# A change to a kernel

A Trainium2 kernel in raw Bass. Each change is traced through the code before it is run; then its result is given, and at the end why.

## The inputs

From the reference program:

~~~python
kernel_name = 'mk_decoder_preln_d1_seqx_r4_34af18'
~~~

The reference program's inputs, by name, type and shape:

~~~text
x: float32 [4, 512, 512]
ctx_1024: float32 [4, 512, 256]
L0_attn_Wq: float32 [512, 512]
L0_attn_bq: float32 [512]
L0_attn_Wk: float32 [512, 64]
L0_attn_bk: float32 [64]
L0_attn_Wv: float32 [512, 64]
L0_attn_bv: float32 [64]
L0_attn_Wo: float32 [512, 512]
L0_attn_bo: float32 [512]
L0_xattn_in_proj_w: float32 [512, 256]
L0_xattn_conv_w: float32 [512, 1, 4]
L0_xattn_conv_b: float32 [512]
L0_xattn_x_proj_w: float32 [48, 512]
L0_xattn_dt_proj_w: float32 [512, 16]
L0_xattn_dt_proj_b: float32 [512]
L0_xattn_A_log: float32 [512, 16]
L0_xattn_D: float32 [512]
L0_ffn_router_weight: float32 [16, 512]
L0_ffn_e_bias: float32 [16]
L0_ffn_w_up: float32 [16, 512, 256]
L0_ffn_w_down: float32 [16, 256, 512]
L0_ffn_shared_up: float32 [512, 1024]
L0_ffn_shared_down: float32 [1024, 512]
~~~

## The kernel

This version passes the check below. Parts that the changes do not touch are left out, as marked.

~~~python
import math
import concourse.bass as bass
from concourse import mybir
from contextlib import ExitStack
F32 = mybir.dt.float32
BF16 = mybir.dt.bfloat16
I32 = mybir.dt.int32
U32 = mybir.dt.uint32
ALU = mybir.AluOpType
ACT = mybir.ActivationFunctionType
AX = mybir.AxisListType
P = 128
B, T, D = 4, 512, 512
DC = 256
H, KV, DH = 16, 2, 32
N, R, TAPS = 16, 16, 4
NT = T // P
KD = D // P
KC = DC // P
STEPS = B * H
# ... lines 21 to 35 left out
        self.sem = ctx.enter_context(nc.semaphore(name))
# ... lines 37 to 49 left out
        self.sem = ctx.enter_context(nc.semaphore(name))
        self.step, self.count = step, 0
    def tick(self, n):
        assert n == self.count, (n, self.count)
        self.count += 1
        return self.step
    def upto(self, n):
        return (n + 1) * self.step
class Room:
    def __init__(self, flat, first=0):
# ... lines 60 to 70 left out
def project(nc, d, keep, ctx):
    sb = Room(keep["low"], keep["scan_end"])
    def signal(name, step=1):
        return Signal(nc, ctx, "a_" + name, step)
# ... lines 75 to 104 left out
    stats = sb([P, NT, 6])
    mean_var = sb([P, NT, 2])
    rstd = sb([P, NT])
    bank = [keep["ps"][:, i, :] for i in range(8)]
    four = range(4)
    LAST = B - 1
    KVD = KV * DH
    def x_rows(b):
        return keep["attn"][:, b, :].rearrange("p (t c) -> p t c", t=NT)
# ... lines 114 to 129 left out
    s_x = keep["s_x"]
# ... lines 131 to 150 left out
    def sync(sp):
# ... lines 152 to 154 left out
        def load_x(b):
            sp.dma_start(x_rows(b), d["x"][b, :, :].rearrange("(t p) c -> p t c", p=P)).then_inc(s_x[b].sem, s_x[b].tick(0))
# ... lines 157 to 216 left out
        for n, (s, c, first) in enumerate(((0, 0, 0), (1, 0, 0), (0, R, R), (1, R, R + N))):
# ... lines 218 to 272 left out
        def query(b, m, first=0, end=KD):
# ... lines 274 to 343 left out
    def scalar(act):
        act.wait_ge(s_const.sem, s_const.upto(5))
        act.activation(warm[:, :], eps[:, 0:1], ACT.Sqrt)
        def deviation(b, first=0, end=NT):
# ... lines 348 to 366 left out
                act.activation(keep["acc"][:, b, l * D:(l + 1) * D], skip_bank(b, l)[:, :], ACT.Copy).then_inc(act_du.sem, act_du.tick(4 * b + l))
# ... lines 368 to 384 left out
        for b in range(B):
            for j in four:
# ... lines 387 to 391 left out
                act.activation(xp[:, j, TAPS - 1:], bank[j][:, :], ACT.Copy).then_inc(act_xp.sem, act_xp.tick(4 * b + j))
# ... lines 393 to 395 left out
            for k in four:
                act.wait_ge(pe_xt.sem, pe_xt.upto(4 * b + k))
                act.activation(x_n_t(b, k), bank[4 + k][:, :], ACT.Copy).then_inc(act_xt.sem, act_xt.tick(4 * b + k))
# ... lines 399 to 406 left out
            if b == 0:
                act.wait_ge(s_wq.sem, s_wq.upto(1))
                act.activation(bq[:, :], bq[:, :], ACT.Copy, scale=DH ** -0.5).then_inc(act_bq_alog.sem, act_bq_alog.tick(0))
# ... lines 410 to 425 left out
    def vector(dve):
        def moments(b, first=0, end=NT):
            if b == 0:
                dve.wait_ge(s_x0[first // 2].sem, s_x0[first // 2].upto(0))
            else:
                dve.wait_ge(s_x[b].sem, s_x[b].upto(0))
            for t in range(first, end):
                if b > 0:
                    dve.wait_ge(dve_xn.sem, dve_xn.upto(4 * (b - 1) + 3))
                dve.bn_stats(stats[:, t, :], x_rows(b)[:, t, :]).then_inc(dve_st.sem, dve_st.tick(4 * b + t))
            for t in range(first, end):
                dve.wait_ge(dve_st.sem, dve_st.upto(4 * b + t))
                settle(dve, s_settle.sem)
                dve.bn_aggr(mean_var[:, t, :], stats[:, t, :]).then_inc(dve_ag.sem, dve_ag.tick(4 * b + t))
        def normalize(b, first=0, end=NT):
            dve.wait_ge(act_sd.sem, act_sd.upto(root_at(b, first)))
            dve.reciprocal(rstd[:, first:end], rstd[:, first:end]).then_inc(dve_rstd.sem, dve_rstd.tick(root_at(b, first)))
            dve.wait_ge(dve_rstd.sem, dve_rstd.upto(root_at(b, first)))
            for t in range(first, end):
                dve.tensor_scalar(x_rows(b)[:, t, :], x_rows(b)[:, t, :], mean_var[:, t, 0:1], rstd[:, t:t + 1],
                                              ALU.subtract, ALU.mult).then_inc(dve_xn.sem, dve_xn.tick(4 * b + t))
# ... lines 447 to 492 left out
        for b in range(B):
# ... lines 494 to 513 left out
            if b == 0:
                dve.wait_ge(act_bq_alog.sem, act_bq_alog.upto(1))
                dve.tensor_scalar(keep["a_flat"][:, :].rearrange("p (n k) -> p k n", k=KD), a_log[:, :, :], -1.0, None, ALU.mult)
# ... lines 517 to 520 left out
        for l in (2, 3):
            dve.wait_ge(pe_du.sem, pe_du.upto(4 * LAST + l))
            dve.tensor_copy(keep["acc"][:, LAST, l * D:(l + 1) * D], skip_bank(LAST, l)[:, :]).then_inc(dve_skip.sem, dve_skip.tick(l - 2))
# ... lines 524 to 527 left out
UNITS = PAIRS * NT
def mix(nc, d, keep, ctx, first):
    sb = Room(keep["low"], keep["scan_end"])
    def signal(name):
        return Signal(nc, ctx, "b_" + name)
# ... lines 533 to 542 left out
    r_all = sb([P, T])
    cy = [arena[:, 9 * SLOT + 2 * PW:9 * SLOT + 2 * PW + D], sb([P, D])[:, :]]
    bank = [keep["ps"][:, i, :] for i in range(8)]
    sc = keep["ps"][:, 0:2, :]
    da, yb, tb, ob = bank[2:4], bank[4:6], bank[6], bank[7]
    off = [P * j * (j + 1) // 2 for j in range(NT)]
# ... lines 549 to 564 stand in the diff
    for g in range(UNITS + 3):
        if spread_in(g) is not None:
            turn["r", spread_in(g)] = len(turn)
        if 0 <= g - 2 < UNITS:
            for part in range(1 if (g - 2) % NT < 2 else 2):
                turn[g - 2, part] = len(turn)
    def last_turn(unit):
        return turn[unit, 0 if unit % NT < 2 else 1] if unit >= 0 else -1
# ... lines 573 to 594 stand in the diff
            pool.tensor_tensor(du, dt, du, ALU.mult).then_inc(pool_du.sem, pool_du.tick(j))
        def weigh(unit):
            i, k = unit // KD, unit % KD
            if unit == (B - 1) * N * KD:
# ... lines 599 to 601 left out
            if unit >= 4:
                pool.wait_ge(dve_scan.sem, dve_scan.upto(unit - 4))
            pool.tensor_tensor(dbu[:, k, :], keep["du"][i // N][:, k * T:(k + 1) * T], b_all[i % 2][:, :], ALU.mult).then_inc(pool_dbu.sem, pool_dbu.tick(unit))
        def add(n):
            i, t = n // 2, 2 * (n % 2) + 1
            pool.wait_ge(act_cy.sem, act_cy.upto(n))
            if n >= 2:
# ... lines 609 to 619 stand in the diff
        weigh(1)
        for g in range(UNITS + 3):
# ... lines 622 to 624 left out
                add(g - 3)
            if g + 1 < UNITS:
# ... lines 627 to 641 stand in the diff
                if unit >= 1:
                    pe.wait_ge(act_p.sem, act_p.upto(2 * (unit - 1) + x))
                pe.matmul(sc[:, x, n - P:n], ident_bf[:, :], mask[:, :], start=True, stop=False, skip_group_check=True)
            for x in range(2):
                r = (2 * half + x) * DH
                last = pe.matmul(sc[:, x, 0:n], keep["attn"][r:r + DH, b, m * T + j * P:m * T + (j + 1) * P],
                                 k_4[r:r + DH, b, m // 2, 0:n], start=False, stop=True, skip_group_check=True)
            last.then_inc(pe_s.sem, pe_s.tick(unit))
        def turn_prob(unit, part):
            j = unit % NT
            if part == 0:
                pe.wait_ge(act_p.sem, act_p.upto(2 * unit + 1))
            if turn[unit, part] == 0:
                pe.wait_ge(first["dve_skip"].sem, first["dve_skip"].upto(1))
            if turn[unit, part] >= 1:
                pe.wait_ge(act_turn.sem, act_turn.upto(turn[unit, part] - 1))
            for n, x in enumerate(heads_of(unit, part)):
# ... lines 659 to 661 left out
            last.then_inc(pe_turn.sem, pe_turn.tick(turn[unit, part]))
        def weigh_v(unit):
            b, m, half, j = place(unit)
            pe.wait_ge(act_turn.sem, act_turn.upto(last_turn(unit)))
            if unit % 8 == 0 and unit >= 8:
                pe.wait_ge(dve_out.sem, dve_out.upto(unit // 8 - 1))
            for t in range(j + 1):
                for x in range(2):
                    r, at = (2 * half + x) * DH, (x * (j + 1) + t) * P
                    last = pe.matmul(ob[r:r + DH, j * P:(j + 1) * P],
                                     keep["v"][:, b * KV + m // 2, t * DH:(t + 1) * DH], prob_t[unit % 2][:, at:at + P],
                                     start=(t == 0), stop=(t == j))
            last.then_inc(pe_pv.sem, pe_pv.tick(unit))
        def spread(quad):
            pe.wait_ge(dve_rinv.sem, dve_rinv.upto(quad))
            if turn["r", quad] >= 1:
                pe.wait_ge(act_turn.sem, act_turn.upto(turn["r", quad] - 1))
            for j in range(NT):
                for h in range(4):
                    last = pe.matmul(tb[h * DH:(h + 1) * DH, j * P:(j + 1) * P], rinv[:, h, j:j + 1].broadcast_to([P, DH]),
                                     ident[:, :], start=True, stop=True)
            last.then_inc(pe_turn.sem, pe_turn.tick(turn["r", quad]))
        def turn_state(n, which):
            i, t = n // 2, 2 * (n % 2) + which
            if n % 2 == 0 and which == 0:
                pe.wait_ge(dve_scan.sem, dve_scan.upto(4 * i + 3))
            if which == 0 and n >= 1:
                pe.wait_ge(dve_acc.sem, dve_acc.upto(n - 1))
            if which == 0 and n == 0:
                pe.wait_ge(first["act_du"].sem, first["act_du"].upto(4 * (B - 1) + 1))
            if which == 1 and n >= 1:
                pe.wait_ge(act_cy.sem, act_cy.upto(n - 1))
# ... lines 694 to 711 stand in the diff
        for g in range(UNITS):
            late = (g - 3) % NT >= 2
            if 0 <= g - 2 < UNITS and late:
                turn_state(g - 2, 0)
            if 0 <= g - 3 < UNITS:
                weigh_v(g - 3)
            if 0 <= g - 2 < UNITS:
                if not late:
                    turn_state(g - 2, 0)
                if spread_in(g) is not None:
                    spread(spread_in(g))
                else:
                    turn_prob(g - 2, 0)
                turn_state(g - 2, 1)
            if g + 1 < UNITS:
                scores(g + 1)
            if g >= 2 and spread_in(g) is not None:
# ... lines 729 to 753 stand in the diff
            if unit >= 2:
                act.wait_ge(dve_scan.sem, dve_scan.upto(unit - 2))
            act.activation(da[unit % 2][:, :], keep["dt"][i // N][:, k * T:(k + 1) * T], ACT.Exp,
                                       scale=keep["a_flat"][:, unit % (N * KD):unit % (N * KD) + 1]).then_inc(act_da.sem, act_da.tick(unit))
        def exponent(unit, x):
# ... lines 759 to 762 left out
            act.activation(prob[:, x, off[j]:off[j] + n], sc[:, x, 0:n], ACT.Exp, bias=neg_max[unit % 2][:, x:x + 1],
                                      accum_out=row_sum[unit // 8 % 2][:, 2 * half + x, j:j + 1]).then_inc(act_p.sem, act_p.tick(2 * unit + x))
        def turned(unit, part):
            n = (unit % NT + 1) * P
            first, heads = heads_of(unit, part)[0], len(heads_of(unit, part))
            act.wait_ge(pe_turn.sem, pe_turn.upto(turn[unit, part]))
            if part == 0 and unit >= 2:
                act.wait_ge(pe_pv.sem, pe_pv.upto(unit - 2))
            act.activation(prob_t[unit % 2][:, first * n:(first + heads) * n], tb[:, 0:heads * n], ACT.Copy).then_inc(act_turn.sem, act_turn.tick(turn[unit, part]))
        def spread(quad):
            act.wait_ge(pe_turn.sem, pe_turn.upto(turn["r", quad]))
            if quad >= 1:
                act.wait_ge(dve_out.sem, dve_out.upto(quad - 1))
            act.activation(r_all[:, :], tb[:, :], ACT.Copy).then_inc(act_turn.sem, act_turn.tick(turn["r", quad]))
        def weigh_c(n):
            i, t = n // 2, 2 * (n % 2) + 1
            act.wait_ge(pe_y.sem, pe_y.upto(2 * n + 1))
            if n == 0:
                act.wait_ge(s_k.sem, s_k.upto(KEYS - 1))
# ... lines 782 to 787 stand in the diff
        act.wait_ge(first["pe_du"].sem, first["pe_du"].upto(4 * B - 1))
        decay(0)
        decay(1)
        act.wait_ge(s_k.sem, s_k.upto(KEYS - 1))
        act.wait_ge(first["b"].sem, first["b"].upto(B - 1))
        for g in range(UNITS + 3):
            if g < UNITS:
                exponent(g, 0)
                exponent(g, 1)
            if spread_in(g) is not None:
                spread(spread_in(g))
            elif 0 <= g - 2 < UNITS:
                turned(g - 2, 0)
            if g + 1 < UNITS:
                decay(2 * g + 2)
            if 0 <= g - 2 < UNITS:
                weigh_c(g - 2)
                if spread_in(g) is not None:
                    turned(g - 2, 0)
                if (g - 2) % NT >= 2:
# ... lines 808 to 817 stand in the diff
            dve.wait_ge(pe_s.sem, pe_s.upto(unit))
            dve.tensor_reduce(neg_max[unit % 2][:, :], sc[:, :, 0:n], AX.X, ALU.max, negate=True).then_inc(dve_max.sem, dve_max.tick(unit))
        def scan(unit):
            i, k = unit // KD, unit % KD
            dve.wait_ge(act_da.sem, act_da.upto(unit))
            dve.wait_ge(pool_dbu.sem, pool_dbu.upto(unit))
            if k == 0 and i >= 2:
                dve.wait_ge(pe_y.sem, pe_y.upto(4 * (i - 2) + 3))
            dve.tensor_tensor_scan(state[i % 2][:, k, :], da[unit % 2][:, :], dbu[:, k, :], 0.0, ALU.mult, ALU.add).then_inc(dve_scan.sem, dve_scan.tick(unit))
        def weigh_c(n):
            i, t = n // 2, 2 * (n % 2)
            dve.wait_ge(pe_y.sem, pe_y.upto(2 * n))
            if n >= 2:
# ... lines 831 to 841 stand in the diff
                quad = g // 8 - 1
                dve.wait_ge(act_p.sem, act_p.upto(2 * g - 1))
                dve.reciprocal(rinv[:, :, :], row_sum[quad % 2][:, :, :]).then_inc(dve_rinv.sem, dve_rinv.tick(quad))
            if g < UNITS:
                top(g)
                scan(2 * g)
# ... lines 848 to 860 stand in the diff
LATE = 4 * T
class Router:
    def __init__(self, nc, ctx, keep, r, room):
        self.keep, self.r = keep, r
# ... lines 865 to 924 left out
        for out, pattern, first, per_partition in (
                (self.falling, [[-1, E]], E, 0), (self.row_start, [[P, E]], 0, 0), (self.tile_id, [[1, SLOT_TILES]], 0, 0),
                (self.row_id, [[1, P]], 0, 0), (self.tile_row, [[P, SLOT_TILES + 1]], 0, 0),
                (self.token_hi, [[0, 2], [1, B * NT]], 1, 0), (self.token_lo, [[P, 2], [0, B * NT]], 0, 1)):
# ... lines 929 to 1067 left out
def close(nc, d, keep, r):
    ctx = ExitStack()
    with ctx:
        sb = r["room"]
        def signal(name, step=1):
            return Signal(nc, ctx, "c_" + name, step)
        ident, attn = keep["ident"], keep["attn"]
# ... lines 1075 to 1079 left out
        wo = keep["wo"]
# ... lines 1081 to 1083 left out
        r["h_last"] = [attn[:, 0, m * T:(m + 1) * T] for m in range(EARLY)] \
            + [attn[:, 3, (m + 2) * T:(m + 3) * T] for m in range(2)] + [r["late"][:, m * T:(m + 1) * T] for m in range(4)]
        r["s_down_last"] = [attn[:, 1, m * D:(m + 1) * D] for m in range(EARLY)] \
            + [attn[:, 2 + m // 4, m % 4 * D:(m % 4 + 1) * D] for m in range(FK - EARLY)]
# ... lines 1088 to 1091 left out
        x1 = keep["x1"]
        norm_t = x1
        z = [attn[:, b, :].rearrange("p (t c) -> p t c", c=D) for b in range(B)]
        bo = keep["bo"]
# ... lines 1096 to 1099 left out
        stats = [[sb([P, NT, 6]) for s in range(2)] for n in range(2)]
        mean_var = [[sb([P, NT, 2]) for s in range(2)] for n in range(2)]
        rstd = [[sb([P, NT]) for s in range(2)] for n in range(2)]
        bank = [keep["ps"][:, i, :] for i in range(8)]
        first = project(nc, d, keep, ctx)
        scan = mix(nc, d, keep, ctx, first)
        router = Router(nc, ctx, keep, r, [r["w_all"][:, e, :] for e in (7, 13, 0, 1)])
        four, eight = range(4), range(FK)
        LAST = B - 1
        s_wo, s_bo, s_x = keep["s_wo"], keep["s_bo"], keep["s_x"]
        s_up_in = signal("s_up", 16)
        s_keep = signal("keep", 16)
        s_w_r, s_down_in = signal("w_r", 16), [signal(f"s_down{s}", 16) for s in range(2)]
        r["s_late"] = s_down_in[1]
        s_const, s_settle_dve, s_settle_pe = signal("const"), keep["s_settle"], keep["s_settle_pe"]
        pe_wo, pe_zt, pe_nt, pe_lg, pe_lt, pe_up, pe_down = [signal("pe_" + n) for n in ("wo", "zT", "nT", "lg", "lT", "up", "down")]
# ... lines 1116 to 1122 stand in the diff
                return bank[(1, 4, 5, 0)[t]]
            return bank[2 + t % 2 + 4 * (t // 2)] if b > 0 else bank[2 + t % 2]
        routed = tiles(nc, d, keep, ctx, r, bank, dve_base, pool_sq)
        block = ctx.enter_context(nc.Block())
        @block.sync
        def _(sp):
            first["sync"](sp)
            scan["sync"](sp)
# ... lines 1131 to 1142 left out
            sp.wait_ge(s_const.sem, s_const.upto(1))
            sp.dma_start(w_r[:, :, 0:E], d["w_r"].rearrange("(k p) n -> p k n", p=P)).then_inc(s_w_r.sem, s_w_r.tick(0))
            sp.dma_start(router.bias[:, :], d["e_bias"].rearrange("(a n) -> a n", a=1).broadcast_to([P, E])).then_inc(router.s_bias, 16)
# ... lines 1146 to 1154 stand in the diff
            sp.wait_ge(s_keep.sem, s_keep.upto(B - 1))
            sp.wait_ge(pe_nt.sem, pe_nt.upto(4 * LAST + 3))
# ... lines 1157 to 1180 left out
        def _(pool):
            first["gpsimd"](pool)
# ... lines 1183 to 1193 stand in the diff
            router.constants(pool)
            def square(b):
                for m in eight:
                    pool.wait_ge(act_relu.sem, act_relu.upto(FK * b + m))
                    pool.tensor_tensor(hidden(b, m), hidden(b, m), hidden(b, m), ALU.mult).then_inc(pool_sq.sem, pool_sq.tick(FK * b + m))
# ... lines 1199 to 1202 left out
            for i in range(2):
                pool.indirect_dma_start(out=r["x_first"][:, i, :], out_offset=None, in_=d["norm_rows"],
                                        in_offset=bass.IndirectOffsetOnAxis(ap=r["token_i"][:, i:i + 1], axis=0)).then_inc(r["s_x"][i], 16)
# ... lines 1206 to 1208 left out
            routed["gpsimd"](pool)
        @block.tensor
# ... lines 1211 to 1225 stand in the diff
                    if 4 * b + l >= 2:
                        pe.wait_ge(dve_g.sem, dve_g.upto(4 * b + l - 2))
# ... lines 1228 to 1251 left out
            def up(b, first, end):
                for m in range(first, end):
                    n = FK * b + m
# ... lines 1255 to 1261 stand in the diff
            def down(b, t):
                out = down_bank(b, t)
                if b == 0 and t >= 2:
                    pe.wait_ge(dve_base.sem, dve_base.upto(t - 2))
                elif b == 1:
# ... lines 1267 to 1269 left out
                for m in eight:
                    if t == 0:
                        pe.wait_ge(pool_sq.sem, pool_sq.upto(FK * b + m))
                    last = pe.matmul(out[:, :], hidden(b, m)[:, t * P:(t + 1) * P], weights(b, m), start=(m == 0), stop=(m == FK - 1))
                last.then_inc(pe_down.sem, pe_down.tick(4 * b + t))
            def down_by_part(b):
                pe.wait_ge(s_down_in[1].sem, s_down_in[1].upto(FK - 1))
                pe.wait_ge(dve_base.sem, dve_base.upto(4 * b - 1))
                for m in eight:
                    pe.wait_ge(pool_sq.sem, pool_sq.upto(FK * b + m))
# ... lines 1280 to 1287 left out
            def turn_first():
                pe.wait_ge(act_relu.sem, act_relu.upto(FK * B - 1))
                pe.wait_ge(r["s_x"][0], 16)
# ... lines 1291 to 1293 left out
            def down_first_parts(b):
                pe.wait_ge(r["s_routed"], 1)
                pe.wait_ge(pool_sq.sem, pool_sq.upto(FK * b + EARLY - 1))
                for t in four:
                    if t == NT - 1:
                        pe.wait_ge(act_first.sem, act_first.upto(0))
# ... lines 1300 to 1316 stand in the diff
            up(0, 0, 2)
            turn_logits(0)
# ... lines 1319 to 1326 left out
            up(0, 6, 7)
            turn_n(1, 2)
# ... lines 1329 to 1335 stand in the diff
            turn_z(3, 0)
            down(0, 1)
# ... lines 1338 to 1363 left out
        def _(act):
            first["scalar"](act)
            scan["scalar"](act)
# ... lines 1367 to 1377 left out
            def turned(b, first):
                act.wait_ge(dve_x2.sem, dve_x2.upto(4 * b + 3))
                for k in (first, first + 1):
                    act.wait_ge(pe_nt.sem, pe_nt.upto(4 * b + k))
                    act.activation(norm_t[b][:, k, :], bank[6 + k % 2][:, :], ACT.Copy).then_inc(act_nt.sem, act_nt.tick(4 * b + k))
            def relu(b, first, end):
                for m in range(first, end):
# ... lines 1385 to 1388 left out
            first_deviation(0)
            silu(0)
# ... lines 1391 to 1398 stand in the diff
            relu(0, 0, 1)
            silu(3)
# ... lines 1401 to 1403 left out
            turned(1, 0)
            relu(0, 6, 7)
            turned(1, 2)
            second_deviation(2)
            relu(0, 7, 8)
            turned(2, 0)
            turned(2, 2)
            second_deviation(3)
            relu(1, 0, 2)
            turned(3, 0)
            relu(1, 2, 3)
            turned(3, 2)
# ... lines 1416 to 1424 left out
            act.activation(r["x_t"][0], bank[0][:, :], ACT.Copy).then_inc(act_first.sem, act_first.tick(0))
            routed["scalar"](act)
        @block.vector
        def _(dve):
            first["vector"](dve)
# ... lines 1430 to 1450 stand in the diff
                dve.wait_ge(act_sd1.sem, act_sd1.upto(b))
                dve.reciprocal(rstd[0][b % 2][:, :], rstd[0][b % 2][:, :]).then_inc(dve_rs1.sem, dve_rs1.tick(b))
                dve.wait_ge(dve_rs1.sem, dve_rs1.upto(b))
                for t in four:
                    dve.tensor_scalar(z[b][:, t, :], x1[b][:, t, :], mean_var[0][b % 2][:, t, 0:1], rstd[0][b % 2][:, t:t + 1],
                                      ALU.subtract, ALU.mult).then_inc(dve_z.sem, dve_z.tick(4 * b + t))
            def gate(b):
                for l in four:
                    dve.wait_ge(pe_zt.sem, pe_zt.upto(4 * b + l))
                    dve.tensor_tensor(acc(b, l), bank[4 + l % 2][:, :], acc(b, l), ALU.mult).then_inc(dve_g.sem, dve_g.tick(4 * b + l))
                for l in four:
                    dve.wait_ge(dve_g.sem, dve_g.upto(4 * b + l))
                    dve.tensor_tensor(acc(b, l), x1[b][:, l, :], acc(b, l), ALU.add).then_inc(dve_x2.sem, dve_x2.tick(4 * b + l))
                for l in four:
                    dve.wait_ge(dve_x2.sem, dve_x2.upto(4 * b + l))
                    settle(dve, s_settle_dve.sem)
                    dve.bn_stats(stats[1][b % 2][:, l, :], acc(b, l)).then_inc(dve_st2.sem, dve_st2.tick(4 * b + l))
                for l in four:
                    dve.wait_ge(dve_st2.sem, dve_st2.upto(4 * b + l))
                    settle(dve, s_settle_dve.sem)
                    dve.bn_aggr(mean_var[1][b % 2][:, l, :], stats[1][b % 2][:, l, :]).then_inc(dve_ag2.sem, dve_ag2.tick(4 * b + l))
            def normalize_n(b):
# ... lines 1473 to 1475 left out
                for t in four:
                    dve.tensor_scalar(z[b][:, t, :], acc(b, t), mean_var[1][b % 2][:, t, 0:1], rstd[1][b % 2][:, t:t + 1],
                                      ALU.subtract, ALU.mult).then_inc(dve_n.sem, dve_n.tick(4 * b + t))
# ... lines 1479 to 1487 left out
            def base(b, t):
                dve.wait_ge(pe_down.sem, pe_down.upto(4 * b + t))
# ... lines 1490 to 1505 stand in the diff
            normalize_z(3)
            add_logits(0)
# ... lines 1508 to 1538 left out
def experts(nc, d, keep):
    ctx = ExitStack()
    with ctx:
        sb = Room(keep["low"])
        r = {
# ... lines 1544 to 1548 left out
            "s_w_up": ctx.enter_context(nc.semaphore("d_weights_up")),
            "s_w_down": ctx.enter_context(nc.semaphore("d_weights_down")),
            "s_routed": ctx.enter_context(nc.semaphore("d_routed")),
# ... lines 1552 to 1554 left out
            "s_x": [ctx.enter_context(nc.semaphore(f"e_x{s}")) for s in range(3)],
# ... lines 1556 to 1558 left out
def tiles(nc, d, keep, ctx, r, bank, dve_base, pool_sq):
    def sb(name, shape, dt=F32):
        return ctx.enter_context(nc.sbuf_tensor(name, shape, dt))
# ... lines 1562 to 1571 left out
    s_x = r["s_x"]
# ... lines 1573 to 1585 left out
    LAST = SLOT_TILES - 1
# ... lines 1587 to 1590 left out
    def sync(sp):
# ... lines 1592 to 1595 left out
        with sp.Fori(0, B) as b:
            for t in range(NT):
                pair.wait(sp, b * NT + t, "second")
                sp.dma_start(d["out"][b, t * P:(t + 1) * P, :], keep["acc"][:, b, t * D:(t + 1) * D]).then_inc(s_o, 16)
        sp.wait_ge(s_o, 16 * TT)
    def gpsimd(pool):
        def load(i):
            if i >= XB:
                pe_x.wait(pool, i - XB, "xT")
            pool.indirect_dma_start(out=x_in[i % XB], out_offset=None, in_=d["norm_rows"],
                                    in_offset=bass.IndirectOffsetOnAxis(ap=r["token_i"][:, i:i + 1], axis=0))\
                .then_inc(s_x[i % XB], 16)
# ... lines 1608 to 1618 left out
    def tensor(pe):
# ... lines 1620 to 1622 left out
        def turn(i):
            s = i % 2
            pe.wait_ge(s_x[i % XB], (i // XB) * 16 + 16)
# ... lines 1626 to 1659 left out
        pe.wait_ge(pool_sq.sem, pool_sq.upto(FK_S * B - 1))
# ... lines 1661 to 1692 left out
    def vector(dve):
# ... lines 1694 to 1709 left out
        for t in range(TT):
            dve.wait_ge(s_g[t], 16)
            acc = keep["acc"][:, t // NT, (t % NT) * D:(t % NT + 1) * D]
# ... lines 1713 to 1722 left out
def decoder_layer(nc, d):
    with ExitStack() as ctx:
        def sb(name, shape, dt=F32):
            return ctx.enter_context(nc.sbuf_tensor(name, shape, dt))
        keep = {
            "ident": sb("ident", [P, P]),
            "ident_bf": sb("ident_bf", [P, P], BF16),
            "mask": sb("mask", [P, P], BF16),
            "logits": sb("logits", [P, B, NT * E]),
            "acc": sb("acc", [P, B, NT * D]),
            "attn": sb("attn", [P, B, NT * D]),
# ... lines 1734 to 1744 left out
        keep["ps"] = ctx.enter_context(nc.psum_tensor("ps", [P, 8, 512], F32))[:, :, :]
# ... lines 1746 to 1797 left out
~~~

## The check

Each version is built for the chip and then run in the instruction-level simulator with its race detector on. The run must end, and the outputs must be finite and agree with the reference within bounds. A version can fail by a data race, a semaphore race, a deadlock, NaN or inf, wrong values, a read of memory that it has not written, or a refusal by the build. The simulator fills memory that was never written with NaN and refuses most reads of bytes that still belong to an earlier tile.

## Change 1, to the kernel above

~~~diff
--- before.py
+++ after.py
@@ -549,16 +549,26 @@
     pe_s, pe_turn, pe_y, pe_pv = [signal("pe_" + n) for n in ("s", "turn", "y", "pv")]
     act_da, act_p, act_turn, act_cy = [signal("act_" + n) for n in ("da", "p", "turn", "cy")]
     dve_max, dve_scan, dve_acc, dve_rinv, dve_out, dve_res = [signal("dve_" + n) for n in ("max", "scan", "acc", "rinv", "out", "res")]
+    act_out = signal("act_out")
     pool_dbu, pool_acc, pool_du, pool_xb = [signal("pool_" + n) for n in ("dbu", "acc", "du", "xb")]
     pe_out = signal("pe_out")
-    out_bank = bank[0:4]
-    x1 = keep["x1"][0]
+    out_half = sc[:, 0, DC:]
+    x1 = keep["x1"]
     s_b_all, s_k = keep["s_b_all"], keep["s_k"]
     KEYS = 4 * KV * B
     def place(unit):
         p, j = unit // NT, unit % NT
         quad, half = p // 2, p % 2
         return quad // NT, quad % NT, half, j
+    OUTS = 2 * NT * (B - 1)
+    FIRST_OUT = 8 * NT + NT - 1
+    def out_in(g):
+        n = (g - FIRST_OUT) // NT
+        return n if g % NT == FIRST_OUT % NT and 0 <= n < OUTS else None
+    def out_place(n):
+        return n // (2 * NT), n // 2 % NT, n % 2
+    def x_rows(b):
+        return (keep["attn"][:, b, :] if b < B - 1 else keep["x1"][b].rearrange("p t c -> p (t c)")).rearrange("p (t c) -> p t c", c=D)
     def spread_in(g):
         return (g - 10) // 8 if g >= 10 and g % 8 == 2 else None
     turn = {}
@@ -573,22 +583,38 @@
     def heads_of(unit, part):
         return (0, 1) if unit % NT < 2 else (part,)
     def sync(sp):
-        def preload(n):
-            if n == 0:
-                sp.wait_ge(pool_dbu.sem, pool_dbu.upto(3 * N * KD - 1))
-                sp.wait_ge(act_da.sem, act_da.upto(3 * N * KD - 1))
-                sp.dma_start(keep["bo"], d["bo"].rearrange("(a n) -> a n", a=1).broadcast_to([P, D])).then_inc(keep["s_bo"].sem, keep["s_bo"].tick(0))
-            if n < KD:
-                sp.dma_start(keep["wo"][:, n, :], d["wo"][n * P:(n + 1) * P, :]).then_inc(keep["s_wo"].sem, keep["s_wo"].tick(n))
-            elif n < KD + 8:
-                for q in (2 * (n - KD), 2 * (n - KD) + 1):
-                    b, t = q // NT, q % NT
-                    sp.dma_start(keep["x1"][b][:, t, :], d["x"][b, t * P:(t + 1) * P, :]).then_inc(keep["s_x"][b].sem, keep["s_x"][b].tick(1 + t))
+        def load_wo():
+            sp.wait_ge(pool_dbu.sem, pool_dbu.upto(N * KD - 1))
+            for k in range(KD):
+                sp.dma_start(keep["wo"][:, k, :], d["wo"][k * P:(k + 1) * P, :]).then_inc(keep["s_wo"].sem, keep["s_wo"].tick(k))
+        def load_bo():
+            sp.wait_ge(pool_dbu.sem, pool_dbu.upto(3 * N * KD - 1))
+            sp.dma_start(keep["bo"], d["bo"].rearrange("(a n) -> a n", a=1).broadcast_to([P, D])).then_inc(keep["s_bo"].sem, keep["s_bo"].tick(0))
+        def load_x(b):
+            if b < B - 1:
+                sp.wait_ge(pe_out.sem, pe_out.upto(2 * NT * (b + 1) - 1))
+            for t in range(NT):
+                sp.dma_start(x_rows(b)[:, t, :], d["x"][b, t * P:(t + 1) * P, :]).then_inc(keep["s_x"][b].sem, keep["s_x"][b].tick(1 + t))
         for i in range(2, STEPS):
             sp.wait_ge(pool_dbu.sem, pool_dbu.upto(4 * (i - 2) + 3))
             sp.dma_start(b_all[i % 2][:, :], d["b_flat"][i:i + 1, :].broadcast_to([P, T])).then_inc(s_b_all[i % 2].sem, s_b_all[i % 2].tick(i // 2))
-            if i >= STEPS - 14:
-                preload(i - (STEPS - 14))
+            if i == N + 1:
+                load_wo()
+            elif i == 2 * N + 4:
+                load_x(0)
+            elif i == 3 * N + 4:
+                load_x(1)
+            elif i == 3 * N + 6:
+                load_bo()
+            elif i == 3 * N + 8:
+                load_x(B - 1)
+        load_x(2)
+    def with_bias(pool, b, t):
+        if b == 0 and t == 0:
+            pool.wait_ge(keep["s_bo"].sem, keep["s_bo"].upto(0))
+        if t == 0:
+            pool.wait_ge(keep["s_x"][b].sem, keep["s_x"][b].upto(NT))
+        pool.tensor_tensor(x_rows(b)[:, t, :], x_rows(b)[:, t, :], keep["bo"], ALU.add).then_inc(pool_xb.sem, pool_xb.tick(4 * b + t))
     def gpsimd(pool):
         def last_batch(j):
             dt, du = [keep[n][B - 1][:, j * T:(j + 1) * T] for n in ("dt", "du")]
@@ -609,11 +635,6 @@
                 pool.wait_ge(pool_acc.sem, pool_acc.upto(n - 2))
             acc = keep["acc"][:, i // N, t * D:(t + 1) * D]
             pool.tensor_tensor(acc, acc, cy[n % 2][:, :], ALU.add).then_inc(pool_acc.sem, pool_acc.tick(n))
-        def with_bias(t):
-            if t == 0:
-                pool.wait_ge(keep["s_bo"].sem, keep["s_bo"].upto(0))
-                pool.wait_ge(keep["s_x"][0].sem, keep["s_x"][0].upto(NT))
-            pool.tensor_tensor(x1[:, t, :], x1[:, t, :], keep["bo"], ALU.add).then_inc(pool_xb.sem, pool_xb.tick(t))
         pool.wait_ge(first["dve_dt"].sem, first["dve_dt"].upto(4 * B - 1))
         pool.wait_ge(first["pe_rows"].sem, first["pe_rows"].upto(B - 1))
         weigh(0)
@@ -627,15 +648,15 @@
                 weigh(2 * g + 3)
             if g < KD:
                 last_batch(g)
-            if g == UNITS + 1:
-                with_bias(0)
-            elif g == UNITS + 2:
-                for t in range(1, NT):
-                    with_bias(t)
+            if g >= UNITS - 1:
+                for t in (0, 1):
+                    with_bias(pool, (g - UNITS + 1) // 2, 2 * ((g - UNITS + 1) % 2) + t)
     def tensor(pe):
         def scores(unit):
             b, m, half, j = place(unit)
             n = (j + 1) * P
+            if j == 2 and out_in(unit - 3) is not None:
+                pe.wait_ge(act_out.sem, act_out.upto(out_in(unit - 3)))
             if (b, m, half, j) == (B - 1, 0, 0, 0):
                 pe.wait_ge(s_k.sem, s_k.upto(KEYS - 1))
             for x in range(2):
@@ -694,18 +715,18 @@
             for k in range(KD):
                 last = pe.transpose(yb[which][:, k * P:(k + 1) * P], state[i % 2][:, k, t * P:(t + 1) * P], ident[:, :])
             last.then_inc(pe_y.sem, pe_y.tick(2 * n + which))
-        def project_out(first, end):
-            for n in range(first, end):
-                t, k = n // KD, n % KD
-                if n == 0:
-                    pe.wait_ge(keep["s_wo"].sem, keep["s_wo"].upto(KD - 1))
-                    pe.wait_ge(act_p.sem, act_p.upto(2 * UNITS - 1))
-                if n == 2 * KD:
-                    pe.wait_ge(dve_scan.sem, dve_scan.upto(2 * UNITS - 1))
-                last = pe.matmul(out_bank[t], keep["attn"][:, 0, k * T + t * P:k * T + (t + 1) * P], keep["wo"][:, k, :],
+        def project_out(n):
+            b, t, h = out_place(n)
+            if n == 0:
+                pe.wait_ge(keep["s_wo"].sem, keep["s_wo"].upto(KD - 1))
+            if n % (2 * NT) == 0:
+                pe.wait_ge(dve_out.sem, dve_out.upto(NT * (b + 1) - 1))
+            if n == OUTS - 1:
+                pe.wait_ge(act_p.sem, act_p.upto(2 * UNITS - 2))
+            for k in range(KD):
+                last = pe.matmul(out_half, keep["attn"][:, b, k * T + t * P:k * T + (t + 1) * P], keep["wo"][:, k, h * DC:(h + 1) * DC],
                                  start=(k == 0), stop=(k == KD - 1))
-                if k == KD - 1:
-                    last.then_inc(pe_out.sem, pe_out.tick(t))
+            last.then_inc(pe_out.sem, pe_out.tick(n))
         pe.wait_ge(first["q"].sem, first["q"].upto(4 * (B - 1) + 1))
         pe.wait_ge(first["kv"].sem, first["kv"].upto(B - 1))
         scores(0)
@@ -729,25 +750,20 @@
                 turn_prob(g - 2, 0)
             if g >= 2 and (g - 2) % NT >= 2:
                 turn_prob(g - 2, 1)
-        project_out(0, 2)
+            if out_in(g) is not None:
+                project_out(out_in(g))
         weigh_v(UNITS - 3)
         turn_state(UNITS - 2, 0)
-        project_out(2, 3)
         turn_prob(UNITS - 2, 0)
         turn_state(UNITS - 2, 1)
-        project_out(3, 5)
         turn_prob(UNITS - 2, 1)
         turn_state(UNITS - 1, 0)
-        project_out(5, 6)
         weigh_v(UNITS - 2)
         turn_prob(UNITS - 1, 0)
         turn_state(UNITS - 1, 1)
-        project_out(6, 8)
         turn_prob(UNITS - 1, 1)
-        project_out(8, 10)
         weigh_v(UNITS - 1)
         spread(spread_in(UNITS + 2))
-        project_out(10, 4 * KD)
     def scalar(act):
         def decay(unit):
             i, k = unit // KD, unit % KD
@@ -782,6 +798,10 @@
             if n >= 2:
                 act.wait_ge(pool_acc.sem, pool_acc.upto(n - 2))
             act.activation(cy[n % 2][:, :], yb[1][:, :], ACT.Copy, scale=keep["c_flat"][:, i * NT + t:i * NT + t + 1]).then_inc(act_cy.sem, act_cy.tick(n))
+        def copy_out(n):
+            b, t, h = out_place(n)
+            act.wait_ge(pe_out.sem, pe_out.upto(n))
+            act.activation(x1[b][:, t, h * DC:(h + 1) * DC], out_half, ACT.Copy).then_inc(act_out.sem, act_out.tick(n))
         act.wait_ge(first["dve_dt"].sem, first["dve_dt"].upto(3))
         act.wait_ge(first["alog"].sem, first["alog"].upto(1))
         act.wait_ge(first["q"].sem, first["q"].upto(4 * B - 1))
@@ -808,10 +828,17 @@
                     turned(g - 2, 1)
             if g + 1 < UNITS:
                 decay(2 * g + 3)
-    def residual(dve, t):
-        dve.wait_ge(pe_out.sem, pe_out.upto(t))
-        dve.wait_ge(pool_xb.sem, pool_xb.upto(t))
-        dve.tensor_tensor(x1[:, t, :], out_bank[t], x1[:, t, :], ALU.add).then_inc(dve_res.sem, dve_res.tick(t))
+            if out_in(g - 1) is not None:
+                copy_out(out_in(g - 1))
+    def residual(dve, b, t):
+        dve.wait_ge(act_out.sem, act_out.upto(2 * (NT * b + t) + 1))
+        dve.wait_ge(pool_xb.sem, pool_xb.upto(NT * b + t))
+        dve.tensor_tensor(x1[b][:, t, :], x1[b][:, t, :], x_rows(b)[:, t, :], ALU.add).then_inc(dve_res.sem, dve_res.tick(NT * b + t))
+    def normalize(dve, quad):
+        b, m = quad // NT, quad % NT
+        dve.wait_ge(pe_pv.sem, pe_pv.upto(8 * quad + 7))
+        dve.wait_ge(act_turn.sem, act_turn.upto(turn["r", quad]))
+        dve.tensor_tensor(keep["attn"][:, b, m * T:(m + 1) * T], ob[:, :], r_all[:, :], ALU.mult).then_inc(dve_out.sem, dve_out.tick(quad))
     def vector(dve):
         def top(unit):
             n = (unit % NT + 1) * P
@@ -831,11 +858,6 @@
                 dve.wait_ge(dve_acc.sem, dve_acc.upto(n - 2))
             acc = keep["acc"][:, i // N, t * D:(t + 1) * D]
             dve.scalar_tensor_tensor(acc, yb[0][:, :], keep["c_flat"][:, i * NT + t:i * NT + t + 1], acc, ALU.mult, ALU.add).then_inc(dve_acc.sem, dve_acc.tick(n))
-        def normalize(quad):
-            b, m = quad // NT, quad % NT
-            dve.wait_ge(pe_pv.sem, pe_pv.upto(8 * quad + 7))
-            dve.wait_ge(act_turn.sem, act_turn.upto(turn["r", quad]))
-            dve.tensor_tensor(keep["attn"][:, b, m * T:(m + 1) * T], ob[:, :], r_all[:, :], ALU.mult).then_inc(dve_out.sem, dve_out.tick(quad))
         dve.wait_ge(first["pe_q"].sem, first["pe_q"].upto(4 * B - 1))
         for g in range(UNITS + 3):
             if g % 8 == 0 and g >= 8:
@@ -848,13 +870,13 @@
                 scan(2 * g + 1)
             if 0 <= g - 2 < UNITS:
                 weigh_c(g - 2)
-            if g == UNITS + 2:
-                residual(dve, 0)
-                residual(dve, 1)
-            if spread_in(g) is not None:
-                normalize(spread_in(g))
+            if g >= UNITS:
+                for t in ((0, 1), (2, 3), ())[g - UNITS]:
+                    residual(dve, 0, t)
+            if spread_in(g) is not None and g < UNITS + 2:
+                normalize(dve, spread_in(g))
     return {"sync": sync, "gpsimd": gpsimd, "tensor": tensor, "scalar": scalar, "vector": vector,
-            "residual": residual, "res": dve_res, "acc": dve_acc, "pool_acc": pool_acc, "out": dve_out, "y": pe_y, "pv": pe_pv, "p": act_p, "s": pe_s,
+            "residual": residual, "res": dve_res, "xb": pool_xb, "with_bias": with_bias, "normalize": normalize, "acc": dve_acc, "pool_acc": pool_acc, "out": dve_out, "y": pe_y, "pv": pe_pv, "p": act_p, "s": pe_s,
             "cy": act_cy, "turn": act_turn, "rinv": dve_rinv}
 CONSTANTS = 12
 EARLY = 2
@@ -1116,7 +1138,8 @@
         act_sd1, act_silu, act_sd2, act_nt, act_relu = [signal("act_" + n) for n in ("sd1", "silu", "sd2", "nT", "relu")]
         dve_x1, dve_st1, dve_ag1, dve_rs1, dve_z, dve_g, dve_x2, dve_st2, dve_ag2, dve_rs2, dve_n, dve_lt, dve_lg, dve_base = [
             signal("dve_" + n) for n in ("x1", "st1", "ag1", "rs1", "z", "g", "x2", "st2", "ag2", "rs2", "n", "lT", "lg", "base")]
-        pool_xb, pool_sq = signal("pool_xb"), signal("pool_sq")
+        pool_xb, pool_sq = scan["xb"], signal("pool_sq")
+        dve_res = scan["res"]
         pe_late, act_first = signal("pe_late"), signal("act_first")
         def down_bank(b, t):
             if b == LAST:
@@ -1146,9 +1169,9 @@
             sp.dma_start(s_up[:, :, :], d["s_up"].rearrange("(k p) n -> p k n", p=P)).then_inc(s_up_in.sem, s_up_in.tick(0))
             sp.dma_start(s_down, d["s_down"].rearrange("(k p) n -> p k n", p=P)).then_inc(s_down_in[0].sem, s_down_in[0].tick(0))
             save(0)
-            sp.wait_ge(pe_wo.sem, pe_wo.upto(4 * (LAST - 1) + 3))
+            sp.wait_ge(pe_wo.sem, pe_wo.upto(3))
             expert(12)
-            sp.wait_ge(pool_xb.sem, pool_xb.upto(4 * (LAST - 1) + 3))
+            sp.wait_ge(pool_xb.sem, pool_xb.upto(4 * LAST + 3))
             expert(15)
             for b in range(1, B):
                 save(b)
@@ -1183,11 +1206,9 @@
             scan["gpsimd"](pool)
             pool.memset(eps[:, :], EPS).then_inc(s_const.sem, s_const.tick(0))
             pool.memset(w_r[:, :, :], 0.0).then_inc(s_const.sem, s_const.tick(1))
-            pool.wait_ge(s_bo.sem, s_bo.upto(0))
-            for b in range(1, B):
-                pool.wait_ge(s_x[b].sem, s_x[b].upto(NT))
+            for b in range(2, B):
                 for t in four:
-                    pool.tensor_tensor(x1[b][:, t, :], x1[b][:, t, :], bo, ALU.add).then_inc(pool_xb.sem, pool_xb.tick(4 * (b - 1) + t))
+                    scan["with_bias"](pool, b, t)
             pool.wait_ge(scan["pool_acc"].sem, scan["pool_acc"].upto(UNITS - 1))
             pool.wait_ge(scan["acc"].sem, scan["acc"].upto(UNITS - 1))
             pool.wait_ge(scan["out"].sem, scan["out"].upto(UNITS // 8 - 1))
@@ -1211,15 +1232,11 @@
         def _(pe):
             first["tensor"](pe)
             scan["tensor"](pe)
-            def project_out(b, first, end):
+            def project_out(first, end):
                 for t in range(first, end):
-                    if b > 1:
-                        pe.wait_ge(dve_x1.sem, dve_x1.upto(4 * (b - 2) + t))
-                    else:
-                        pe.wait_ge(scan["res"].sem, scan["res"].upto(t))
                     for k in four:
-                        last = pe.matmul(bank[t][:, :], attn[:, b, k * T + t * P:k * T + (t + 1) * P], wo[:, k, :], start=(k == 0), stop=(k == 3))
-                    last.then_inc(pe_wo.sem, pe_wo.tick(4 * (b - 1) + t))
+                        last = pe.matmul(bank[t][:, :], attn[:, LAST, k * T + t * P:k * T + (t + 1) * P], wo[:, k, :], start=(k == 0), stop=(k == 3))
+                    last.then_inc(pe_wo.sem, pe_wo.tick(t))
             def turn_z(b, first):
                 pe.wait_ge(act_silu.sem, act_silu.upto(4 * b + 3))
                 for l in (first, first + 1):
@@ -1255,7 +1272,7 @@
                     if n >= 2:
                         pe.wait_ge(act_relu.sem, act_relu.upto(n - 2))
                     else:
-                        pe.wait_ge(dve_x1.sem, dve_x1.upto(4 * (LAST - 1) + n))
+                        pe.wait_ge(dve_x1.sem, dve_x1.upto(n))
                     for k in four:
                         last = pe.matmul(bank[m % 2][:, :], s_up[:, k, m * P:(m + 1) * P], norm_t[b][:, k, :], start=(k == 0), stop=(k == 3))
                     last.then_inc(pe_up.sem, pe_up.tick(n))
@@ -1300,17 +1317,13 @@
                     for m in range(EARLY):
                         last = pe.matmul(down_bank(b, t)[:, :], hidden(b, m)[:, t * P:(t + 1) * P], weights(b, m), start=(m == 0), stop=(m == EARLY - 1))
                     last.then_inc(pe_down.sem, pe_down.tick(4 * b + t))
-            pe.wait_ge(s_wo.sem, s_wo.upto(KD - 1))
-            project_out(1, 0, 4)
+            pe.wait_ge(scan["out"].sem, scan["out"].upto(UNITS // 8 - 1))
+            project_out(0, 3)
             turn_z(0, 0)
-            project_out(2, 0, 1)
             turn_z(0, 2)
-            project_out(2, 1, 4)
-            project_out(3, 0, 1)
+            project_out(3, 4)
             turn_n(0, 0)
-            project_out(3, 1, 2)
             turn_n(0, 2)
-            project_out(3, 2, 4)
             pe.wait_ge(s_w_r.sem, s_w_r.upto(0))
             logits(0)
             pe.wait_ge(s_up_in.sem, s_up_in.upto(0))
@@ -1329,7 +1342,7 @@
             up(0, 7, 8)
             logits(1)
             pe.wait_ge(s_down_in[0].sem, s_down_in[0].upto(0))
-            pe.wait_ge(dve_x1.sem, dve_x1.upto(4 * (LAST - 1) + 3))
+            pe.wait_ge(dve_x1.sem, dve_x1.upto(3))
             down(0, 0)
             turn_logits(1)
             turn_n(2, 0)
@@ -1391,8 +1404,8 @@
             first_deviation(1)
             second_deviation(0)
             turned(0, 0)
+            turned(0, 2)
             silu(1)
-            turned(0, 2)
             first_deviation(2)
             first_deviation(3)
             silu(2)
@@ -1430,21 +1443,22 @@
             scan["vector"](dve)
             def acc(b, t):
                 return keep["acc"][:, b, t * D:(t + 1) * D]
+            st1 = {bt: n for n, bt in enumerate([(b, t) for b in (0, 1) for t in four] + [(2, 0), (2, 1), (3, 0), (3, 1), (2, 2), (2, 3), (3, 2), (3, 3)])}
             def project_out(b, first, end):
                 for t in range(first, end):
-                    if b > 0:
-                        dve.wait_ge(pool_xb.sem, pool_xb.upto(4 * (b - 1) + t))
-                        dve.wait_ge(pe_wo.sem, pe_wo.upto(4 * (b - 1) + t))
-                        dve.tensor_tensor(x1[b][:, t, :], bank[t][:, :], x1[b][:, t, :], ALU.add).then_inc(dve_x1.sem, dve_x1.tick(4 * (b - 1) + t))
-                        dve.wait_ge(dve_x1.sem, dve_x1.upto(4 * (b - 1) + t))
+                    if b == LAST:
+                        dve.wait_ge(pool_xb.sem, pool_xb.upto(4 * b + t))
+                        dve.wait_ge(pe_wo.sem, pe_wo.upto(t))
+                        dve.tensor_tensor(x1[b][:, t, :], bank[t][:, :], x1[b][:, t, :], ALU.add).then_inc(dve_x1.sem, dve_x1.tick(t))
+                        dve.wait_ge(dve_x1.sem, dve_x1.upto(t))
                     else:
-                        if t >= 2:
-                            scan["residual"](dve, t)
-                        dve.wait_ge(scan["res"].sem, scan["res"].upto(t))
-                    dve.bn_stats(stats[0][b % 2][:, t, :], x1[b][:, t, :]).then_inc(dve_st1.sem, dve_st1.tick(4 * b + t))
+                        if b > 0:
+                            scan["residual"](dve, b, t)
+                        dve.wait_ge(dve_res.sem, dve_res.upto(4 * b + t))
+                    dve.bn_stats(stats[0][b % 2][:, t, :], x1[b][:, t, :]).then_inc(dve_st1.sem, dve_st1.tick(st1[b, t]))
             def aggregate(b):
                 for t in four:
-                    dve.wait_ge(dve_st1.sem, dve_st1.upto(4 * b + t))
+                    dve.wait_ge(dve_st1.sem, dve_st1.upto(st1[b, t]))
                     settle(dve, s_settle_dve.sem)
                     dve.bn_aggr(mean_var[0][b % 2][:, t, :], stats[0][b % 2][:, t, :]).then_inc(dve_ag1.sem, dve_ag1.tick(4 * b + t))
             def normalize_z(b):
@@ -1490,16 +1504,18 @@
                 dve.tensor_tensor(acc(b, t), down_bank(b, t)[:, :], acc(b, t), ALU.add).then_inc(dve_base.sem, dve_base.tick(4 * b + t))
             project_out(0, 0, 4)
             aggregate(0)
+            scan["normalize"](dve, UNITS // 8 - 1)
             normalize_z(0)
             project_out(1, 0, 4)
             aggregate(1)
             gate(0)
             project_out(2, 0, 2)
             normalize_n(0)
+            project_out(3, 0, 2)
             normalize_z(1)
             project_out(2, 2, 4)
             aggregate(2)
-            project_out(3, 0, 4)
+            project_out(3, 2, 4)
             aggregate(3)
             normalize_z(2)
             copy_logits(0)
~~~

### Trace

1. Hunks in order.
- New `act_out`; `out_half = sc[:, 0, DC:]` (bank 0, columns 256..511); `x1` becomes the list.
- `OUTS` = 24, `FIRST_OUT` = 35, `out_in`, `out_place`, `x_rows` (`attn` for b<3, `x1[3]` for b=3).
- Sync: `load_wo`, `load_bo`, `load_x` replace `preload`; `with_bias(pool, b, t)` ticks `pool_xb` at 4b+t.
- Pool loop: biases for b=0,1 at g≥UNITS-1.
- `scores`: wait on `act_out` when j==2.
- PE `project_out(n)` into `out_half` inside the loop; tail calls removed.
- ACT `copy_out`; DVE `residual(b,t)`; last `normalize` moved into `close`.
- `close`: `pe_wo`, `dve_x1` cover b=3 only; `pool_xb` shared; `st1` order; `silu(1)` moved.

2. Counts. `place` gives b = unit//32, so UNITS = 128, matching `UNITS // 8 - 1` = 15 quads. `out_in(g)` is set for g = 35, 39, …, 127, n = 0..23, all inside `range(UNITS)`. `copy_out(out_in(g - 1))` runs at ACT steps 36..128, inside `range(UNITS + 3)`. `pool_xb` ticks: g=127 gives 0,1; 128 gives 2,3; 129, 130 give 4..7; `close` adds 8..15. `dve_res`: 0..3 in `mix`, then 4..11. `st1` matches the new DVE call order, b3 t0,1 at 10,11. Every tick assertion holds.

3. Is bank 0 still read when `project_out(n)` writes it? At PE step g=35 the order is `scores(36)` then `project_out(0)`. `scores(36)` waits `act_p.upto(2 * 35 + x)`, so the j=3 reads of unit 35 are over; `top(35)` precedes them through the `neg_max` dependency, whose wait sits in lines left out. Unit 36 has j=0 and uses columns 0..127. For g=127 there is no `scores(128)`; `act_p.upto(2 * UNITS - 2)` = tick 254 = `exponent(127, 0)`, the bank 0 reader, covers columns 256..511.

4. Bank rule. `project_out(0)` writes bank 0, columns 256..511, all 128 partitions, right after `scores(36)` has incremented `pe_s`. That increment releases `top(36)` on DVE, which reads `sc[:, :, 0:128]`, and then `exponent(36, 0)` on ACT. Its own waits are `s_wo`, `dve_out.upto(3)` and nothing on `dve_max` or `act_p` 72. The Trainium skill, page "PSUM — Partial Sum Buffer", states that a TensorE write and a read by another engine in one bank × quadrant collide even at disjoint columns, with an error and wrong data for the reader. So the projection matmuls and `top(36)` are unordered in bank 0. Between them in PE order stand only `turn_prob(g - 2, …)`: g−2 = 33 has j=1, so no second part, and `spread_in(35)` is None. The PE moves from `scores(36)` directly into four 256-column matmuls while DVE is free to start `top(36)`. The conflict recurs for every n up to 22.

5. The copy side. `copy_out(0)` ends ACT step 36, after `exponent(36, 0)`, `exponent(36, 1)`. PE step 36 issues `scores(37)`, j=1, columns 0..255 of bank 0, waiting only on `act_p` 72 and 73. `act_out` is awaited only at j==2 (`out_in(38 - 3)` = 0). So `top(37)` on DVE may read bank 0 while `copy_out(0)` reads columns 256..511. A second unordered same-bank pair. By bytes the copy's range is disjoint from those of `scores(37)` and `top(37)`; `scores(38)`, columns 0..383, is held by `act_out.upto(0)`.

6. Written-bits. `scores(36)`: `start=True` masks 0..127, then accumulates; complete in PE order before `project_out` k=0 clears the bank's bits. The projection group finishes before `scores(37)` starts with `start=True` at 128..255, clearing bits, so its second matmul overwrites 0..127 and adds on 128..255. Matmuls run in program order, so the values are right.

7. Projection inputs. For n=0, `dve_out.upto(3)`: quad 3 is normalized at DVE step 34 (`spread_in(34)` = 3), needing `pe_pv` 31 from `weigh_v(31)` at PE step 34, before step 35. n=8 at g=67 needs quad 7 at step 66; n=16 at g=99 needs quad 11 at 98. No cycle. `load_wo` at i=17 is unit-time about 34 in g; it waits `pool_dbu` 63, which is `weigh(63)` at pool g=30. The i=17 line waits `pool_dbu` 63 too. `weigh` up to 71 needs `b_all` for i=17, sent before. PE waits for `wo` at g=35 without blocking these. Where `wo` and `x1[0..2]` alias `dt`/`du` is in lines left out; no guess is made.

8. `load_x(0)` at i=36 waits `pe_out` 7, n=7 at g=63; i=36 corresponds to g≈70, so satisfied without blocking `b_all`. The DMA overwrites `attn[:, 0]`; its other accessors in `mix` before it are scores of b=0 (PE, earlier than the projection) and `normalize` writes (ordered by `dve_out.upto(3)`). `load_x(1)` at i=52 waits n=15, g=95. `load_x(2)` after the loop waits n=23. `s_x[b]` ticks 1..4, with the full count awaited at `upto(NT)`, so partial counts meet no wait.

9. `residual(0, t)` waits `act_out` 2t+1 and `pool_xb` t: both halves copied, bias added. For b=2, t=3: `act_out` 23. `normalize_z(b)` then writes `z[b]` = `attn[:, b]`, read by `residual` on DVE; `dve_res` wait in `project_out` orders it. Pool at g=127 waits for `s_bo`, `s_x[0]`, both issued by i=54. Ordered.

10. `close` PE. `scan["out"].upto(15)` needs the moved `normalize`, after `project_out(0, 0, 4)` and `aggregate(0)` on DVE, which need nothing from later PE work. `project_out(0, 3)` writes banks 0..2. Bank 0 was last read by `copy_out(23)` at ACT step 128; `normalize(15)` waits `act_turn` of spread 15 at ACT step 130, whose completion follows in FIFO order; `residual(2,3)` comes later, but `act_turn` suffices. Bank 2 (`da`) scans precede `normalize` on DVE. `turn_z(0, 0)` writes banks 4, 5 after `silu(0)`, after `normalize_z(0)`. `z[3]` overwrites `attn[:, 3]` after `dve_x1` 3, after `pe_wo` 3. `up` at n<2 waits `dve_x1` n for banks 0, 1; `project_out(3, 0, 2)` on DVE precedes `normalize_z(1)`, with `turn_n(0, …)` needing no DVE work after `normalize_n(0)`. No deadlock found.

11. Weighing. Counts, values and waits by address all close. The one rule broken on printed lines is the bank rule: steps 4 and 5, bank 0 shared between two engines with no semaphore, first at g=35. If the detector tracks bytes only, the disjoint columns would let the run pass; the Trainium skill does not say how the simulator treats it. The check lists a PSUM bank conflict as a data race, and the pair is unordered on every trip. Forecast: a data race in bank 0 between `project_out(0)` and `top(36)`.

Verdict before the run: it fails with a data race (chance of passing: 36 in 100).

### Result

The version failed with a data race.

~~~text
PsumBankConflict: PSUM bank conflict (core 0): DVE READ(ps) and the earlier PE WRITE(ps) both use PSUM bank 0, partitions 0-31, and nothing orders them: the earlier instruction is PE instruction #1120 and engine DVE is only synchronized with PE instructions through #1116.
Prior Instruction I-3542 :  PE Matmult out=[dt.float32@ps_set+256:[[4096, 128], [1, 256]]] in=[dt.float32@w_all_set+26112:[[32768, 128], [1, 256]], dt.float32@attn_set+1536:[[8192, 128], [1, 128]]] start_tensor_calc=False stop_tensor_calc=True tile_size=(128, 128) tile_position=(0, 0)  update:S[b_pe_out]++1
Current Instruction I-12994 : DVE TensorReduce wait:S[b_pe_s]>=37 out=[dt.float32@low_set+1344:[[3544, 128], [1, 2]]] in=[dt.float32@ps_set:[[4096, 128], [512, 2], [1, 128]]] op=AluOpType.max axis=AxisListType.X negate=True  update:S[b_dve_max]++1
~~~

## Trying a fix

Step 4 found this fault: the PE write at `ps_set+256` is `project_out(0)`, and the DVE read waiting `b_pe_s` >= 37 is `top(36)`. Step 5's `copy_out(0)` against `top(37)` is the same slip. The projection and its copy must finish before `scores(36)`.

~~~diff
--- before.py
+++ after.py
@@ -656,6 +656,6 @@
             b, m, half, j = place(unit)
             n = (j + 1) * P
-            if j == 2 and out_in(unit - 3) is not None:
-                pe.wait_ge(act_out.sem, act_out.upto(out_in(unit - 3)))
+            if out_in(unit - 1) is not None:
+                pe.wait_ge(act_out.sem, act_out.upto(out_in(unit - 1)))
             if (b, m, half, j) == (B - 1, 0, 0, 0):
                 pe.wait_ge(s_k.sem, s_k.upto(KEYS - 1))
@@ -722,6 +722,5 @@
             if n % (2 * NT) == 0:
                 pe.wait_ge(dve_out.sem, dve_out.upto(NT * (b + 1) - 1))
-            if n == OUTS - 1:
-                pe.wait_ge(act_p.sem, act_p.upto(2 * UNITS - 2))
+            pe.wait_ge(act_p.sem, act_p.upto(2 * (FIRST_OUT + NT * n)))
             for k in range(KD):
                 last = pe.matmul(out_half, keep["attn"][:, b, k * T + t * P:k * T + (t + 1) * P], keep["wo"][:, k, h * DC:(h + 1) * DC],
@@ -745,4 +744,6 @@
                     turn_prob(g - 2, 0)
                 turn_state(g - 2, 1)
+            if out_in(g) is not None:
+                project_out(out_in(g))
             if g + 1 < UNITS:
                 scores(g + 1)
@@ -751,6 +752,4 @@
             if g >= 2 and (g - 2) % NT >= 2:
                 turn_prob(g - 2, 1)
-            if out_in(g) is not None:
-                project_out(out_in(g))
         weigh_v(UNITS - 3)
         turn_state(UNITS - 2, 0)
@@ -829,6 +828,6 @@
             if g + 1 < UNITS:
                 decay(2 * g + 3)
-            if out_in(g - 1) is not None:
-                copy_out(out_in(g - 1))
+            if out_in(g) is not None:
+                copy_out(out_in(g))
     def residual(dve, b, t):
         dve.wait_ge(act_out.sem, act_out.upto(2 * (NT * b + t) + 1))
~~~

`exponent(35, 0)`, `project_out(0)`, `copy_out(0)`, `scores(36)` and `top(36)` now form one chain of waits on bank 0, and so on every trip. ACT step 35 needs nothing from `scores(36)`, so no cycle appears; n=23 still waits for tick 254. The remaining risk is a second fault behind the first: aliasing of `x1` or `bo` in left-out lines, or the new order in `close`. A pass is somewhat likelier than not. Chance of passing: 66 in 100.

The patched version passed the check.

The pass confirms the chain on bank 0: the patched version cures the fault, though it was not run on a chip. "must finish before `scores(36)`" is too strong: the rule asks only that the accesses to bank 0 be ordered, so the projection could also follow `exponent(36, 0)` if its copy ended before `scores(37)`. `scores(g + 1)` now waits for the projection and its copy at each of the trips with n<23; for n=23 the chain ends at the copy, as no `scores(128)` follows. That `top(35)` is over by `exponent(35, 0)` rests on the wait in left-out lines that step 3 names. The copy's pair was never reported alone, so its hunk is not proven.

## Why change 1 failed

The rule that decides the case goes by bank × quadrant, not by address: a TensorE write and another engine's read there collide even at disjoint columns. It comes from the message and agrees with the Trainium skill, page "PSUM — Partial Sum Buffer".

Before the change, bank 0 was first projected into after `act_p.upto(2 * UNITS - 1)`, when all score reads were over. By that page a chip would be harmed where the two overlap: `PSUM_COLLISION` and mostly wrong data in the reader, so possibly wrong maxima (not run).

The trace in hindsight. Step 4 decided it. Step 11 has one false sentence: the check as printed lists a data race but does not mention a PSUM bank conflict, so that part of the forecast was a guess; its "on every trip" is also too wide, since no `scores(128)` or `top(128)` follows n=23. Step 2 has a slip that changes nothing: `UNITS // 8 - 1` = 15 is the index of the last quad, and there are sixteen. The result settles the doubt of step 11: for a TensorE write and another engine's read in PSUM the detector works by bank × quadrant, not by bytes. The second fault, step 5, was not reached in the failing run; the patched version does not have it, since `scores(36)` waits for `act_out` 0 and `copy_out(0)` no longer follows the exponents of unit 36. Step 3 rested on a `neg_max` wait in left-out lines; step 7 left the aliasing of `wo` and `x1` open, and the pass shows no race from it.

To carry over. When a change puts a new matmul output into the unused columns of a PSUM bank that other engines use, list every reader and writer of that bank in the same 32-partition quadrants and find, for each pair on two different engines, a chain of waits that orders it; disjoint columns order nothing.
